# Splitting the last input load by partitions instead of rows, with the completion tracking and readers rewired to match

A Trainium2 kernel in raw Bass, reviewed for correctness before it was run.

## The reference

~~~python
import numpy as np
import jax
import jax.numpy as jnp
def _softmax(x, axis=-1):
    return jax.nn.softmax(x, axis=axis)
def _gelu(x):
    return jax.nn.gelu(x, approximate=True)
def _silu(x):
    return jax.nn.silu(x)
def _sigmoid(x):
    return jax.nn.sigmoid(x)
def _layernorm(x, axis=-1, eps=1e-5):
    m = jnp.mean(x, axis=axis, keepdims=True)
    v = jnp.var(x, axis=axis, keepdims=True)
    return (x - m) / jnp.sqrt(v + eps)
def _scatter_add(tgt, idx, src, axis=0):
    return tgt.at[idx].add(src)
def _segment_sum(src, seg, n):
    return jax.ops.segment_sum(src, seg, n)
kernel_name = 'mk_conv_preact_d1_conv_nchw32_a35970'
def setup_inputs(seed: int = 0):
    np.random.seed(seed)
    _w = jnp.asarray
    def _rec_inputs():
        import jax
        import jax.numpy as jnp
        _gk = jax.random.key(seed)
        x = -0.0002928 + 1 * jax.random.normal(jax.random.fold_in(_gk, 1), (8, 32, 128, 128), jnp.float32)
        return x
    x = _rec_inputs()
    def _L0_conv_setup():
        import jax, jax.numpy as jnp
        import numpy as np
        key = jax.random.key(seed)
        k1, k2, k3 = jax.random.split(key, 3)
        x = jax.random.normal(k1, (8, 32, 128, 128), dtype=jnp.float32)
        weight = jax.random.normal(k2, (32, 32, 3, 3), dtype=jnp.float32)
        bias = jax.random.normal(k3, (32,), dtype=jnp.float32)
        return {'x': x, 'weight': weight, 'bias': bias, 'stride': 1, 'padding': 1}
    _L0_conv_all = _L0_conv_setup()
    _L0_conv_in = {k: v for k, v in _L0_conv_all.items() if k in ('weight', 'bias', )}
    del _L0_conv_all
    return {
        "x": x,
        "L0_conv_weight": _L0_conv_in["weight"],
        "L0_conv_bias": _L0_conv_in["bias"],
    }
def reference(x, L0_conv_weight, L0_conv_bias):
    import jax
    import jax.numpy as jnp
    def _L0_conv_ref(x, weight, bias, stride, padding):
        import jax, jax.numpy as jnp
        import numpy as np
        B, C, H, W = x.shape
        O, _, K, _ = weight.shape
        fft_H = 2 ** int(np.ceil(np.log2(H + K - 1)))
        fft_W = 2 ** int(np.ceil(np.log2(W + K - 1)))
        px = jnp.pad(x, ((0, 0), (0, 0), (0, fft_H - H), (0, fft_W - W)))
        fx = jnp.fft.fft2(px, norm='ortho')
        pw = jnp.pad(weight, ((0, 0), (0, 0), (0, fft_H - K), (0, fft_W - K)))
        wf = jnp.fft.fft2(pw, norm='ortho')
        fout = jnp.einsum('bihw,oihw->bohw', fx, wf)
        sp = jnp.fft.ifft2(fout, norm='ortho').real
        out_h = (H + 2 * padding - K) // stride + 1
        out_w = (W + 2 * padding - K) // stride + 1
        sh = (fft_H - out_h) // 2
        sw = (fft_W - out_w) // 2
        out = sp[:, :, sh:sh + out_h, sw:sw + out_w]
        return out + bias[None, :, None, None]
    def _gn(v, G=16, eps=1e-5):
        B_, C_, H_, W_ = v.shape
        g = v.reshape(B_, G, C_ // G, H_, W_)
        m = jnp.mean(g, axis=(2, 3, 4), keepdims=True)
        s = jnp.var(g, axis=(2, 3, 4), keepdims=True)
        return ((g - m) / jnp.sqrt(s + eps)).reshape(v.shape)
    def _ln_c(v, eps=1e-6):
        m = jnp.mean(v, axis=1, keepdims=True)
        s = jnp.var(v, axis=1, keepdims=True)
        return (v - m) / jnp.sqrt(s + eps)
    def _ln_t(v, eps=1e-5):
        m = jnp.mean(v, axis=-1, keepdims=True)
        s = jnp.var(v, axis=-1, keepdims=True)
        return (v - m) / jnp.sqrt(s + eps)
    def _to_tokens(v):
        B_, C_, H_, W_ = v.shape
        return v.reshape(B_, C_, H_ * W_).transpose(0, 2, 1)
    def _from_tokens(t, like):
        B_, C_, H_, W_ = like.shape
        return t.transpose(0, 2, 1).reshape(B_, C_, H_, W_)
    x = x + _L0_conv_ref(_gn(x), L0_conv_weight, L0_conv_bias, 1, 1)
    return x
~~~

## The kernel before

This version passed the check below.

~~~python
import concourse.bass as bass
from concourse import mybir
F32 = mybir.dt.float32
AF = mybir.ActivationFunctionType
ALU = mybir.AluOpType
P = 128
EPS = 1e-5
FFT = 256
FILL = 8
BANK = 512
LANDED = 16
class Queues:
    def __init__(self, nc):
        self.nc = nc
        self.names = {"pe": nc.tensor, "dve": nc.vector, "act": nc.scalar, "pool": nc.gpsimd, "sp": nc.sync}
        self.sems = {}
        self.done = {}
        self.seen = {name: {} for name in self.names}
        self.kept = None
        for name in self.names:
            if name != "sp":
                self.sems[name] = nc.alloc_semaphore(f"done_{name}")
                self.done[name] = 0
    def semaphore(self, name):
        self.sems[name] = self.nc.alloc_semaphore(name)
        self.done[name] = 0
    def _learn(self, name, token):
        for of, value in token.items():
            self.seen[name][of] = max(self.seen[name].get(of, 0), value)
    def __call__(self, name, emit, *needs, mark=False, adds=None):
        engine, seen = self.names[name], self.seen[name]
        if name == "pe" and self.kept is not None:
            self.kept.append((emit, [(of, token[of]) for token, of in needs if seen.get(of, 0) < token[of]], mark))
            for token, of in needs:
                self._learn(name, token)
            if not mark:
                return None
            self.done[name] += 1
            return {**seen, name: self.done[name]}, name
        waits = {}
        for token, of in needs:
            if seen.get(of, 0) < token[of]:
                waits[of] = max(waits.get(of, 0), token[of])
        for token, of in needs:
            self._learn(name, token)
        waits = list(waits.items())
        for of, value in waits[:-1]:
            engine.wait_ge(self.sems[of], value)
        op = emit(engine)
        if waits:
            of, value = waits[-1]
            op.wait_op(self.sems[of], value, "sem-ge")
        if adds is not None:
            of, by = adds, LANDED
        elif mark:
            of, by = name, int(mark)
        else:
            return None
        op.then_inc(self.sems[of], by)
        self.done[of] += by
        return {**seen, of: self.done[of]}, of
    @staticmethod
    def ahead(token, by):
        token, of = token
        return {**token, of: token[of] - by}, of
    def emit_loop(self, times, steps):
        kept, self.kept = self.kept, None
        size = len(kept) // times
        assert size * times == len(kept)
        rounds = [kept[k * size : (k + 1) * size] for k in range(times)]
        seen, plan = {}, []
        for place in range(size):
            waits = {}
            for k in range(times):
                assert rounds[k][place][2] == rounds[0][place][2]
                for of, value in rounds[k][place][1]:
                    value -= k * steps[of]
                    if value > seen.get(of, 0):
                        seen[of] = waits[of] = value
            plan.append(waits)
        for waits in plan:
            for of, value in waits.items():
                assert 0 < value and value + (times - 1) * steps[of] <= self.done[of], (of, value)
        engine = self.names["pe"]
        values, at = {}, {}
        for of in steps:
            first = next(plan[place][of] for place in range(size) if of in plan[place])
            values[of] = engine.alloc_register(f"value_{of}")
            at[of] = first
            engine.reg_mov(values[of], at[of])
        begin = dict(at)
        with engine.Fori(0, times):
            for place in range(size):
                emit, _, mark = rounds[0][place]
                for of, value in plan[place].items():
                    if value != at[of]:
                        engine.reg_add(values[of], values[of], value - at[of])
                        at[of] = value
                    engine.wait_ge(self.sems[of], values[of])
                op = emit(engine)
                if mark:
                    op.then_inc(self.sems["pe"], 1)
            for of in steps:
                engine.reg_add(values[of], values[of], begin[of] + steps[of] - at[of])
def place(img):
    return {6: 7, 7: 6}.get(img, img)
def flat(of):
    return of.rearrange("p b h w -> p (b h w)")
def conv_preact_kernel(nc: bass.Bass, x: bass.AP, wb: bass.AP, out: bass.AP):
    _, B, H, W = x.shape
    NPAIR = B // 2
    C = P // 4
    LO = (FFT - 2 * H) // 4 - 1
    N = H - LO
    ROWS = 11
    NCHUNK = N // ROWS
    REST = 6
    MOST = 126
    LAST = 24
    def sbuf(name, *shape):
        return nc.alloc_sbuf_tensor(name, list(shape), F32).ap()
    def psum(name, *shape):
        return nc.alloc_psum_tensor(name, list(shape), F32).ap()
    put = Queues(nc)
    images = sbuf("images", P, B, H, W)
    pairs = [images[:, 2 * pair : 2 * pair + 2] for pair in range(NPAIR)]
    xts = [images[:, place(img)] for img in range(B)]
    whole, source = flat(images), flat(x)
    wb_sb = sbuf("wb_sb", *wb.shape)
    loaded = {}
    def load(to, of, *needs, by="sp"):
        name = f"load{len(put.sems)}"
        put.semaphore(name)
        return put(by, lambda e: e.dma_start(to, of), *needs, adds=name)
    weights_in = load(wb_sb, wb, by="act")
    eps = sbuf("eps", P, 1)
    eps_ok = put("pool", lambda e: e.memset(eps, EPS * FFT * FFT), mark=True)
    def load_rows(first, last, *needs):
        part = slice(first * W, last * W)
        return load(whole[:, part], source[:, part], *needs)
    loaded[0] = [(rows, load_rows(rows - H // 2, rows, eps_ok)) for rows in (H // 2, H)]
    loaded[1] = [(H, load_rows(H, 2 * H))]
    second = load_rows(2 * H, 3 * H + 1)
    loaded[2] = [(H, second)]
    third = load_rows(3 * H + 1, 5 * H + 1)
    loaded[3] = [(1, second), (H, third)]
    loaded[4] = [(H, third)]
    begin = load_rows(5 * H + 1, B * H - LAST)
    loaded[5] = [(1, third), (H, begin)]
    loaded[7] = [(H, begin)]
    loaded[6] = [(H - LAST, begin), (H, load_rows(B * H - LAST, B * H))]
    def rows_in(img, last):
        return [token for k, (_, token) in enumerate(loaded[img]) if k == 0 or loaded[img][k - 1][0] < last]
    NUMBERS = 8 * H * W
    pair = sbuf("pair", P, P // 2, 2)
    w_sb = sbuf("w_sb", P, 4 * P)
    half = sbuf("half", P, 2 * C)
    avg = sbuf("avg", P, P)
    warm = sbuf("warm", P, 1)
    idle = sbuf("idle", P, 1)
    bias_sb = sbuf("bias_sb", P, 1)
    turn = sbuf("turn", 6, 2, 4)[:, :, 0:2]
    pair_ok = put("pool", lambda e: e.memset(pair, 1.0 / NUMBERS), mark=True)
    for step, base in ((-1, 0), (1, 1)):
        pair_ok = put(
            "pool",
            lambda e: e.affine_select(
                out=pair, in_=pair, pattern=[[2 * step, P // 2], [0, 2]], base=base,
                channel_multiplier=-step, compare_op=ALU.is_ge, fill=0.0,
            ),
            pair_ok, mark=True,
        )
    pair2 = pair.rearrange("p a b -> p (a b)")
    pair_ok = put(
        "pool", lambda e: e.tensor_add(half, pair2[:, 0 : 2 * C], pair2[:, 2 * C : 4 * C]), pair_ok, mark=True
    )
    avg_ok = put(
        "pool",
        lambda e: e.tensor_add(
            avg.rearrange("p (q c) -> p q c", q=4), *(
                half[:, k * C : (k + 1) * C].unsqueeze(1).to_broadcast([P, 4, C]) for k in range(2)
            )
        ),
        pair_ok, mark=True,
    )
    put("act", lambda e: e.activation(warm, eps, AF.Sqrt), eps_ok)
    gs = [sbuf(f"g{k}", P, N, N) for k in range(2)]
    first_sums = sbuf("first_sums", P, 2, 2)
    sums = [sbuf(f"sums{k}", P, 3) for k in range(2)]
    unused = sbuf("unused", P, H * W)
    origins = [sbuf(f"origin{img}", P, 1) for img in range(B)]
    squares = [sbuf(f"square{img}", P, 1) for img in range(B)]
    variances = [sbuf(f"var{img}", P, 1) for img in range(B)]
    stds = [sbuf(f"std{img}", P, 1) for img in range(B)]
    rstds = [sbuf(f"rstd{img}", P, 2) for img in range(B)]
    pss = [psum(f"ps{k}", P, NCHUNK, BANK) for k in range(2)]
    ps_ms = psum("ps_m", P, BANK)
    ps_w = psum("ps_w", P, BANK)
    first_ok, pilot_ok, origin_ok, sums_ok, group_ok, means_read = {}, {}, {}, {}, {}, {}
    normal, conv_ok, biased, added = {}, {}, {}, {}
    def take_first(img, *needs):
        first_ok[img] = put(
            "pool", lambda e: e.tensor_copy(sums[(img - 1) % 2][:, 2:3], xts[img][:, 0, 0:1]),
            *rows_in(img, H if img == B - 2 else 1), *needs, *([group_ok[img - 3]] if img > 3 else []), mark=True,
        )
    def pilot(img):
        pilot_ok[img] = put(
            "pe", lambda e: e.matmul(ps_w[:, img : img + 1], avg, xts[img][:, 0, 0:1], start=True, stop=True),
            *rows_in(img, 1), avg_ok, mark=True,
        )
    def to_sum(img, part):
        return first_sums[:, part, :] if img == 0 else sums[img % 2]
    def parts(img):
        return [slice(0, H // 2), slice(H // 2, H)] if img == 0 else [slice(0, H)]
    def sum_up(img):
        sums_ok.setdefault(img, [])
        for k, rows in enumerate(parts(img)):
            piece = xts[img][:, rows, :].rearrange("p h w -> p (h w)")
            sums_ok[img].append(
                put(
                    "dve",
                    lambda e: e.tensor_reduce(to_sum(img, k)[:, 0:1], piece, mybir.AxisListType.X, ALU.add),
                    *rows_in(img, rows.stop),
                    *([group_ok[img - 2]] if img > 1 else []), mark=True,
                )
            )
    def pilot_back(img):
        of = ps_w[:, img : img + 1] if img < 2 else ps_ms[:, 2:3]
        origin_ok[img] = put(
            "act",
            lambda e: e.activation(origins[img], of, AF.Identity, scale=-float(NUMBERS // 8)),
            *([pilot_ok[img]] if img < 2 else [group_ok[img - 1], *rows_in(img, H)]), mark=True,
        )
    def sum_squares(img):
        sums_ok.setdefault(img, [])
        for k, rows in enumerate(parts(img)):
            piece = xts[img][:, rows, :].rearrange("p h w -> p (h w)")
            sums_ok[img].append(
                put(
                    "act",
                    lambda e: e.activation(
                        unused[:, rows.start * W : rows.stop * W], piece, AF.Square, bias=origins[img],
                        accum_out=to_sum(img, k)[:, 1:2],
                    ),
                    origin_ok[img], *rows_in(img, rows.stop), *([group_ok[img - 2]] if img > 1 else []), mark=True,
                )
            )
    def group(img, part=0):
        last = len(parts(img)) - 1
        of = to_sum(img, part)
        ok = put(
            "pe",
            lambda e: e.matmul(
                ps_ms[:, 0 : of.shape[1]], avg, of, start=(part == 0), stop=(part == last)
            ),
            *(sums_ok[img][part :: last + 1]), *([first_ok[img + 1]] if img and img + 1 < B else []),
            avg_ok, *means_read.get(img - 1, ()), mark=part == last,
        )
        if part == last:
            group_ok[img] = ok
    def take_std(img):
        square_ok = put(
            "act",
            lambda e: e.activation(squares[img], ps_ms[:, 0:1], AF.Square, bias=origins[img]),
            group_ok[img], origin_ok[img], mark=True,
        )
        var_ok = put(
            "dve",
            lambda e: e.tensor_scalar(variances[img], ps_ms[:, 1:2], squares[img], None, op0=ALU.subtract),
            square_ok, mark=True,
        )
        std_ok = put(
            "act",
            lambda e: e.activation(stds[img], variances[img], AF.Sqrt, bias=eps, scale=float(FFT * FFT)),
            var_ok, mark=True,
        )
        rstd_ok = put("dve", lambda e: e.reciprocal(rstds[img][:, 0:1], stds[img]), std_ok, mark=True)
        shift_ok = put(
            "dve",
            lambda e: e.tensor_scalar(
                rstds[img][:, 1:2], ps_ms[:, 0:1], rstds[img][:, 0:1], -1.0, op0=ALU.mult, op1=ALU.mult
            ),
            rstd_ok, mark=True,
        )
        means_read[img] = (shift_ok,)
    def normalize(img):
        xt, g, rstd = xts[img], gs[img % 2], rstds[img]
        normal[img] = []
        if img + 1 == B:
            ok = put(
                "act",
                lambda e: e.activation(
                    g, xt[:, LO:H, LO:W], AF.Identity, bias=rstd[:, 1:2], scale=rstd[:, 0:1]
                ),
                *means_read[img], *rows_in(img, H), *conv_ok.get(img - 2, ()), mark=3,
            )
            normal[img] = [put.ahead(ok, 2), put.ahead(ok, 1)]
            sums_ok[B] = [ok, put("dve", lambda e: e.tensor_copy(idle, eps), eps_ok, mark=True)]
            return
        for rows in (slice(0, ROWS + 1), slice(ROWS + 1, N)) if img == 0 else (slice(0, N),):
            ok = put(
                "act",
                lambda e: e.activation(
                    g[:, rows, :], xt[:, LO + rows.start : LO + rows.stop, LO:W], AF.Identity,
                    bias=rstd[:, 1:2], scale=rstd[:, 0:1],
                ),
                *means_read[img], *rows_in(img, H), *conv_ok.get(img - 2, ()), mark=rows.start == 0,
            )
            if ok:
                normal[img].append(ok)
        pilot_back(img + 1)
        normal[img].append(origin_ok[img + 1])
    def add_bias(*imgs):
        xt = pairs[imgs[0] // 2] if len(imgs) == 2 else xts[imgs[0]].unsqueeze(1)
        low = xt[:, :, N:H, :].rearrange("p b h w -> p b (h w)")
        right = xt[:, :, 0:N, N:W]
        free = [token for img in imgs for token in (*normal[img], *sums_ok[img])]
        free += [bias_ok] + ([warm_ok] if 0 in imgs else [])
        marks = (False, 2) if len(imgs) == 2 else (imgs[0] >= B - 2, True)
        tokens = []
        for part, mark in zip((low, right), marks):
            tokens.append(
                put(
                    "pool", lambda e: e.tensor_scalar(part, part, 1.0, bias_sb, op0=ALU.mult, op1=ALU.add),
                    *free, mark=mark,
                )
            )
        for img in imgs:
            biased[img] = [token for token in tokens if token]
    def multiply(img, n, products=range(4)):
        g = gs[img % 2]
        ps = pss[img % 2][:, n, 0 : ROWS * N].rearrange("p (r w) -> p r w", w=N)
        for k in products:
            dr, dc = k // 2, k % 2
            rows = min(ROWS, N - dr - n * ROWS)
            top = n * ROWS + dr
            needs = [normal[img][min(n, 1)]] + added.get(img - 2, [])
            ok = put(
                "pe",
                lambda e, k=k, dc=dc, rows=rows, top=top: e.matmul(
                    ps[:, 0:rows, 0 : N - dc], w_sb[:, k * P : (k + 1) * P],
                    g[:, top : top + rows, dc:N],
                    start=(k == 0), stop=(k == 3),
                ),
                *needs, mark=k == 3,
            )
        if ok:
            conv_ok[img] = [ok]
    def add(img, first, last):
        part = xts[img][:, first * ROWS : last * ROWS, 0:N].rearrange("p (n r) w -> p n r w", r=ROWS)
        ps = pss[img % 2][:, first:last, 0 : ROWS * N].rearrange("p n (r w) -> p n r w", w=N)
        ok = put(
            "dve",
            lambda e: e.scalar_tensor_tensor(part, in0=ps, scalar=bias_sb, in1=part, op0=ALU.add, op1=ALU.add),
            *conv_ok[img], bias_ok, mark=True,
        )
        added.setdefault(img, []).append(ok)
    put.semaphore("stored")
    put.semaphore("moved")
    def store(to, of, *needs, by="sp"):
        return put(by, lambda e: e.dma_start(to, of), *needs, adds="moved" if by == "pool" else "stored")
    most = (2 * H - REST) * W
    def finished(*imgs):
        return [token for img in imgs for token in (*biased[img], *added[img])]
    def keep_warm(first, times, *needs):
        piece = xts[0][:, first : first + FILL, :].rearrange("p h w -> p (h w)")
        for _ in range(times):
            ok = put(
                "pe", lambda e: e.matmul(pss[1][:, 0, :], avg, piece, start=True, stop=True),
                *rows_in(0, first + FILL), *needs, mark=True,
            )
        return ok
    pilot(0)
    pilot_back(0)
    sum_up(0)
    sum_squares(0)
    keep_warm(0, 2)
    group(0, 0)
    taps = wb_sb[:, 0 : 15 * C].rearrange("p (a b o) -> p a b o", a=5, b=3)
    w5 = w_sb.rearrange("p (dr dc r k) -> p dr dc r k", dr=2, dc=2, r=2)
    places = {
        0: ((0, slice(0, 1), slice(2, 3)), (1, slice(0, 2), slice(0, 2))),
        1: ((0, slice(0, 2), slice(1, 3)), (1, slice(1, 2), slice(0, 1))),
    }
    w_zero = put("pool", lambda e: e.memset(w_sb, 0.0), mark=True)
    for q in range(4):
        rin, cin = q // 2, q % 2
        to = slice(q * C, (q + 1) * C)
        bias_ok = put("pool", lambda e: e.tensor_copy(bias_sb[to, :], wb_sb[:, 15 * C : 15 * C + 1]), weights_in, mark=True)
        for dc, c, b in places[cin]:
            w_ok = put(
                "pool",
                lambda e: e.tensor_copy(
                    w5[to, :, dc, :, c.start * C : c.stop * C],
                    taps[:, 1 - rin : 5 - rin, b, :].rearrange("p (dr r) b o -> p dr r (b o)", dr=2),
                ),
                w_zero, weights_in, mark=True,
            )
    group(0, 1)
    warm_ok = keep_warm(0, 1, w_ok)
    pilot(1)
    take_std(0)
    normalize(0)
    take_first(2, w_ok)
    turned = put(
        "pool", lambda e: e.dma_start(turn, wb[0:6, 0 : 2 * C].rearrange("p (a b) -> p a b", a=2)[:, :, 0:2]),
        adds="moved",
    )
    sum_squares(1)
    sum_up(1)
    for img in range(B):
        more = img + 1 < B
        put.kept = []
    for img in range(B):
        multiply(img, 0)
        multiply(img, 1, range(3))
        if img:
            add(img - 1, 0, NCHUNK)
            if img == 2:
                store(flat(out[0])[:, :most], flat(pairs[0])[:, :most], begin, *finished(0, 1))
                store(flat(out[0])[MOST:P, most:], flat(pairs[0])[MOST:P, most:], *finished(0, 1))
            if img == 4:
                store(out[1], pairs[1], *finished(2, 3))
            elif 4 < img < B - 1:
                store(out[(img - 1) // 2, :, (img - 1) % 2], xts[img - 1], *finished(img - 1))
        group(img + 1)
        multiply(img, 1, range(3, 4))
        if img + 1 < B:
            take_std(img + 1)
            normalize(img + 1)
            if img < B - 4:
                take_first(img + 3)
            if img == B - 5:
                take_first(img + 4)
            if img in (0, 2):
                add_bias(img, img + 1)
                if img == 2:
                    spread = flat(out[0])[0:MOST, most:].rearrange("(b a) n -> a b n", b=3)
                    moved = store(spread, flat(pairs[0])[0:MOST, most:], *biased[1], turned, by="pool")
            elif img > 2:
                if img == B - 2:
                    number = put.sems["moved"].num
                    put("pool", lambda e: e.dma_reset(range(number, number + 1)), moved)
                add_bias(img + 1)
        multiply(img, 2)
        if img + 2 < B:
            sum_squares(img + 2)
            sum_up(img + 2)
    upper, low = slice(0, N * W), slice(N * W, 2 * H * W)
    store(flat(out[NPAIR - 1])[:, low], flat(pairs[NPAIR - 1])[:, low], *finished(B - 2), biased[B - 1][0])
    add(B - 1, 0, 2)
    add(B - 1, 2, NCHUNK)
    stored = store(
        flat(out[NPAIR - 1])[:, upper], flat(pairs[NPAIR - 1])[:, upper], biased[B - 1][1], *added[B - 1]
    )
    put.emit_loop(NPAIR, {"act": 2 * 5, "dve": 2 * 5, "pool": 2 * 2})
    seen = dict(put.seen["sp"])
    for of, value in stored[0].items():
        seen[of] = max(seen.get(of, 0), value)
    assert all(seen.get(of, 0) == done for of, done in put.done.items()), (seen, put.done)
    put("sp", lambda e: e.wait_ge(put.sems["stored"], put.done["stored"]))
def kernel(x, L0_conv_weight, L0_conv_bias):
    import numpy as np
    import concourse.bacc as bacc
    from concourse.bass_utils import run_bass_kernel_spmd
    x = np.asarray(x)
    B, C, H, W = x.shape
    weight = np.asarray(L0_conv_weight)
    arrays = {
        "x_dram": np.ascontiguousarray(
            x[[place(img) for img in range(B)]].reshape(B, C, H // 2, 2, W // 2, 2).transpose(3, 5, 1, 0, 2, 4)
        ).reshape(4 * C, B, H // 2, W // 2),
        "wb_dram": np.concatenate(
            [
                np.insert(weight.transpose(1, 2, 3, 0)[:, [1, 2, 0, 1]], 2, 0, axis=1).reshape(C, 15 * C),
                np.asarray(L0_conv_bias).reshape(C, 1),
                np.zeros((C, 15), x.dtype),
            ],
            axis=1,
        ),
    }
    nc = bacc.Bacc("TRN2", target_bir_lowering=False, num_devices=1)
    args = [
        nc.dram_tensor(name, a.shape, mybir.dt.from_np(a.dtype), kind="ExternalInput").ap()
        for name, a in arrays.items()
    ]
    shape = (B // 2, P, 2, H // 2, W // 2)
    args.append(nc.dram_tensor("out_dram", shape, F32, kind="ExternalOutput").ap())
    conv_preact_kernel(nc, *args)
    r = run_bass_kernel_spmd(nc, [arrays], core_ids=[0])
    out = np.array(r.results[0]["out_dram"]).reshape(B // 2, P, 2, H // 2, W // 2)
    last = out[0, :126, 1, -6:]
    last[:] = last.reshape(3, 42, *last.shape[1:]).transpose(1, 0, 2, 3).reshape(last.shape)
    out = out.reshape(B // 2, 2, 2, C, 2, H // 2, W // 2)
    out = np.ascontiguousarray(out.transpose(0, 4, 3, 5, 1, 6, 2)).reshape(B, C, H, W)
    return np.ascontiguousarray(out[[place(img) for img in range(B)]])
~~~

## The change

The last part of the input, everything after the first row of image position 5, used to arrive as one large row range and a 24-row remainder, each with its own semaphore. The new version brings in the whole row range with two DMAs from the SP queue, one for partitions 0 to 111 and one for partitions 112 to 127. Both count on one semaphore named `tail`. Every reader of that row range waits for the full count, and the first output store stays paced by the first, larger DMA.

~~~diff
--- before.py
+++ after.py
@@ -115,9 +115,9 @@
     ROWS = 11
     NCHUNK = N // ROWS
     REST = 6
     MOST = 126
-    LAST = 24
+    FIRST = 112
     def sbuf(name, *shape):
         return nc.alloc_sbuf_tensor(name, list(shape), F32).ap()
     def psum(name, *shape):
         return nc.alloc_psum_tensor(name, list(shape), F32).ap()
@@ -127,11 +127,12 @@
     xts = [images[:, place(img)] for img in range(B)]
     whole, source = flat(images), flat(x)
     wb_sb = sbuf("wb_sb", *wb.shape)
     loaded = {}
-    def load(to, of, *needs, by="sp"):
-        name = f"load{len(put.sems)}"
-        put.semaphore(name)
+    def load(to, of, *needs, by="sp", name=None):
+        if name is None:
+            name = f"load{len(put.sems)}"
+            put.semaphore(name)
         return put(by, lambda e: e.dma_start(to, of), *needs, adds=name)
     weights_in = load(wb_sb, wb, by="act")
     eps = sbuf("eps", P, 1)
     eps_ok = put("pool", lambda e: e.memset(eps, EPS * FFT * FFT), mark=True)
@@ -144,12 +145,14 @@
     loaded[2] = [(H, second)]
     third = load_rows(3 * H + 1, 5 * H + 1)
     loaded[3] = [(1, second), (H, third)]
     loaded[4] = [(H, third)]
-    begin = load_rows(5 * H + 1, B * H - LAST)
-    loaded[5] = [(1, third), (H, begin)]
-    loaded[7] = [(H, begin)]
-    loaded[6] = [(H - LAST, begin), (H, load_rows(B * H - LAST, B * H))]
+    put.semaphore("tail")
+    rest = slice((5 * H + 1) * W, B * H * W)
+    begin = load(whole[0:FIRST, rest], source[0:FIRST, rest], name="tail")
+    tail = load(whole[FIRST:P, rest], source[FIRST:P, rest], name="tail")
+    loaded[5] = [(1, third), (H, tail)]
+    loaded[6] = loaded[7] = [(H, tail)]
     def rows_in(img, last):
         return [token for k, (_, token) in enumerate(loaded[img]) if k == 0 or loaded[img][k - 1][0] < last]
     NUMBERS = 8 * H * W
     pair = sbuf("pair", P, P // 2, 2)
@@ -200,9 +203,9 @@
     normal, conv_ok, biased, added = {}, {}, {}, {}
     def take_first(img, *needs):
         first_ok[img] = put(
             "pool", lambda e: e.tensor_copy(sums[(img - 1) % 2][:, 2:3], xts[img][:, 0, 0:1]),
-            *rows_in(img, H if img == B - 2 else 1), *needs, *([group_ok[img - 3]] if img > 3 else []), mark=True,
+            *rows_in(img, 1), *needs, *([group_ok[img - 3]] if img > 3 else []), mark=True,
         )
     def pilot(img):
         pilot_ok[img] = put(
             "pe", lambda e: e.matmul(ps_w[:, img : img + 1], avg, xts[img][:, 0, 0:1], start=True, stop=True),
~~~

## The check

The check is the build for the chip, then a run in the instruction-level simulator with its race detector on. The run must end, and the outputs must be finite and agree with the reference within bounds. The ways it can end:

A. it passes
B. a data race: two accesses to the same memory (SBUF, PSUM or DRAM) that nothing orders, a PSUM bank conflict among them
C. a semaphore race: a wait that different increments can meet, or an increment or clear that is not ordered with a wait and can change what the wait sees
D. deadlock or hang: instructions wait on each other for ever, whether the build finds the cycle, the simulator stops, or the run times out
E. NaN or inf turns up in an output or on the way
F. wrong values: finite, but they differ from the reference by more than the check allows
G. a read of memory that was never written or still holds another tile's data, or an access out of bounds
H. the build refuses the kernel: no space, an operand or instruction that the hardware rules do not allow, or a check of the builder such as low-precision accumulation
I. the chip stops the program with an error

## The review, before the run

With H = W = 64 and B = 8, `rest` is `slice(321*64, 512*64)`, which is 12224 fp32 or 48,896 bytes per partition. The two DMAs cover partitions 0–111 and 112–127 of the same columns. They neither overlap nor leave a gap, and they abut `third`, which ends at row 321.

**Readers of the new range.** These are closed.
- `loaded[5] = [(1, third), (H, tail)]`: row 0 of image 5 is row 320, which `third` loads. Any deeper read also takes `tail`.
- `loaded[6] = loaded[7] = [(H, tail)]`: any read of either image waits for `tail` >= 32. `done["tail"]` is 16 after the first load and 32 after the second, so 32 needs both DMAs in full.
- `take_first` now uses `rows_in(img, 1)`. For images 6 and 7 that is still the full `tail` token, and for image 5 it is `third`.
- `add_bias`, `add` and the later stores get their order through `normal`, `sums_ok` and `conv_ok`. The engines behind those tokens have already waited for 32.

**PE loop.** `emit_loop` knows only act, dve and pool, and a direct load token among the kept instructions would raise a KeyError. `multiply` and `group` still take none. `pilot(1)` is emitted before recording begins. No mark was added or removed, so the steps of 10, 10 and 4 stand.

**Final assertion.** SP learns `tail` = 32 through later DVE and Pool tokens, so `seen == done` still holds.

**Shapes and space.** `LAST` has no remaining use. `load` with a given name skips allocation, and `put.semaphore("tail")` runs first. One semaphore fewer is used. Both partition counts divide by 16, and the row is below 64 KiB. PSUM use, numerics and initialisation are untouched.

**Deadlock.** The loads are issued before any SP wait that depends on compute, so no cycle appears.

**Least trusted place.** This is the remaining use of `begin`:

`store(flat(out[0])[:, :most], flat(pairs[0])[:, :most], begin, *finished(0, 1))`

The token `begin` is now `tail` = 16, while the same semaphore goes on to 32. SP has learned only the `eps_ok` token so far, so `seen["sp"]` has no `tail` entry. A real `wait_ge(tail, 16)` is therefore emitted on SP.

The two increments of 16 come from DMAs issued one after the other, with no wait between them. Nothing orders these increments. The Trainium skill, "DMA: Bandwidth & Descriptors", says that completion is not FIFO per issuing engine. It also says that each of up to 16 engines adds its own 1, so with two DMAs on one semaphore an intermediate threshold can be reached by a mixture of both. Here 10 increments from the first and 6 from the second would pass the wait with the first still in flight.

Issuing both from SP does not close this. The other needs of the store do not close it either: `finished(0, 1)` concerns images 0 and 1, whose work never waits for `tail`.

The bytes stored belong to images 0 and 1 and were loaded earlier, so an early pass harms no value. The wait only paces the store. A race detector that checks semaphores does not need a harmed byte: a threshold of 16 against two unordered increments of 16 is ambiguous by itself.

The rest of the kernel avoids this shape. Every other load has its own semaphore. `stored` is waited on only at its total. The second `moved` DMA waits for `turned` before it is issued. Before the change, `begin` was the only increment on its semaphore, so 16 had one meaning.

The remaining route to a pass is a detector that treats DMAs of one queue as finishing in order.

Chances: A 18%, B 4%, C 72%, D 1%, E 0.5%, F 1%, G 1%, H 2%, I 0.5%.

Forecast: C

## The result

The version failed with a semaphore race.

~~~text
SemaphoreRace: SP (I-132) waits for semaphore $110 tail >= 16, which can be met by SP (I-56) (incremented it to 16) and also by SP (I-57) (incremented it to 32): on hardware the wait may pass after either.
~~~

## The repair

A later version passed the same check. Against the failing version:

~~~diff
--- before.py
+++ after.py
@@ -128,10 +128,9 @@
     whole, source = flat(images), flat(x)
     wb_sb = sbuf("wb_sb", *wb.shape)
     loaded = {}
-    def load(to, of, *needs, by="sp", name=None):
-        if name is None:
-            name = f"load{len(put.sems)}"
-            put.semaphore(name)
+    def load(to, of, *needs, by="sp"):
+        name = f"load{len(put.sems)}"
+        put.semaphore(name)
         return put(by, lambda e: e.dma_start(to, of), *needs, adds=name)
     weights_in = load(wb_sb, wb, by="act")
     eps = sbuf("eps", P, 1)
@@ -146,12 +145,11 @@
     third = load_rows(3 * H + 1, 5 * H + 1)
     loaded[3] = [(1, second), (H, third)]
     loaded[4] = [(H, third)]
-    put.semaphore("tail")
     rest = slice((5 * H + 1) * W, B * H * W)
-    begin = load(whole[0:FIRST, rest], source[0:FIRST, rest], name="tail")
-    tail = load(whole[FIRST:P, rest], source[FIRST:P, rest], name="tail")
-    loaded[5] = [(1, third), (H, tail)]
-    loaded[6] = loaded[7] = [(H, tail)]
+    begin = load(whole[0:FIRST, rest], source[0:FIRST, rest])
+    tail = load(whole[FIRST:P, rest], source[FIRST:P, rest])
+    loaded[5] = [(1, third), (1, begin), (H, tail)]
+    loaded[6] = loaded[7] = [(0, begin), (H, tail)]
     def rows_in(img, last):
         return [token for k, (_, token) in enumerate(loaded[img]) if k == 0 or loaded[img][k - 1][0] < last]
     NUMBERS = 8 * H * W
~~~

## Which parts matter

Each of these was run through the same check:

- only the part of the repair at lines 149 to 154 (from `put.semaphore("tail")`) of the failing version: passed the check

## Why

**The fault.** The two new loads count on one semaphore:

`begin = load(whole[0:FIRST, rest], source[0:FIRST, rest], name="tail")`
`tail = load(whole[FIRST:P, rest], source[FIRST:P, rest], name="tail")`

Each adds `LANDED`, which is 16. The bookkeeping in `done["tail"]` goes from 0 to 16 to 32, so the token `begin` means `tail` >= 16 and the token `tail` means `tail` >= 32. Those are the values the tool prints for I-56 and I-57.

The bookkeeping assumes that the increments arrive in code order. Both DMAs are issued from SP with no wait between them, so nothing orders their increments. Reaching 32 proves that both have landed. Reaching 16 proves neither in particular.

The value 16 is waited on in one place, a line that the change did not touch:

`store(flat(out[0])[:, :most], flat(pairs[0])[:, :most], begin, *finished(0, 1))`

By then SP has learned only `eps_ok`, so `seen["sp"]` holds nothing for `tail` and the wait is not dropped. `begin` is the first need and others follow, so it becomes a separate `engine.wait_ge` on SP. Every other use takes the token `tail`, whose value is 32. The SP wait of the message at `tail >= 16` can therefore only be this one.

Before the change, `begin` was the only load on its own semaphore, and 16 had one meaning. The change gave the semaphore a second increment and left the old threshold in use.

**The repair.** The calls lose `name="tail"`, and `put.semaphore("tail")` goes. Each load then gets its own semaphore with a single increment of 16. The store's wait can be met by the first load alone, so its meaning is restored and the check is not merely silenced.

The lists change with it, because one token no longer counts both loads.
- `loaded[5] = [(1, third), (1, begin), (H, tail)]`: `rows_in(5, 1)` gives only `third`, since 1 < 1 is false. `rows_in(5, H)` gives all three.
- `loaded[6] = loaded[7] = [(0, begin), (H, tail)]`: `rows_in(img, 1)` gives both, since 0 < 1.

Had the lists kept only `tail`, readers of images 5 to 7 would have had no wait of their own on the first load's semaphore (not run).

The run of the part at lines 149 to 154 alone passed, so these lines are the cure. Removing the `name=None` argument from `load` is tidying: without a name, the helper already allocates a new semaphore. The partition split and the shorter `rows_in(img, 1)` in `take_first` remain in the passing version and are not at fault.

**What is not settled.** Dropping `begin` from the store's needs should also remove the ambiguous wait, at the cost of the pacing (not run). No run shows in which order the two loads complete on a chip.

## On a chip

On a chip the wait could pass with the first load still in flight, because "DMA: Bandwidth & Descriptors" in the Trainium skill says that completion is not FIFO per issuing engine and that two DMAs in flight on one semaphore can fill a threshold together. By the code the harm here would be to timing only: the store sends images 0 and 1, which earlier loads brought in, and every reader of the new range is held until 32, by its own wait or through the token of an engine that has waited. No chip run is shown.

## The review in hindsight

The review was right, in both the letter and the place. The deciding step was to follow the token `begin` out of the changed block to a line outside the diff, the store at `img == 2`, and to ask what 16 means on a semaphore that goes on to 32. It then checked that `seen["sp"]` has no `tail` entry, so that the wait is really emitted.

It also separated the ambiguous threshold from damage to bytes, and so did not clear the wait merely because the stored data was safe. The chance left for a pass rested on a detector that might treat DMAs of one queue as finishing in order. The run settles that for these two loads: this one did not. One slip did no harm: the loads are not issued before any SP wait on compute, since SP first waits for `eps_ok`, but that Pool memset itself waits for nothing, so no cycle follows.

## What to carry to other kernels

When a change makes two DMAs count on one semaphore, list every wait on it, including those in lines the change leaves alone. With both in flight, only the total is a sound threshold; an intermediate value names no particular transfer, even when one engine issues both. If one transfer must be awaited alone, give it its own semaphore, or issue the other only behind a wait for it; with separate semaphores, it is safe to make every reader of the combined range wait for both. A wait that only paces other work is still judged by the check.
